# A change to a kernel

A Trainium2 kernel in raw Bass. Each change is traced through the code before it is run; then its result is given, and at the end why.

## The inputs

From the reference program:

~~~python
kernel_name = 'mk_cond_resid_d2_seqx_r4_56b5e0'
_drawn_inputs = setup_inputs
def setup_inputs(seed: int=0):
    np.random.seed(seed)
    _w = jnp.asarray
    def _rec_inputs():
        import jax
        import jax.numpy as jnp
        _rk = jax.random.key(seed)
        x = -0.000125 + 0.9999 * jax.random.normal(jax.random.fold_in(_rk, 1), (128, 64, 512), jnp.float32)
        _lenS = 64 - jax.random.randint(jax.random.fold_in(_rk, 7), (128,), 0, max(1, 64 // 4) + 1, jnp.int32)
        _lenS2 = 64 - jax.random.randint(jax.random.fold_in(_rk, 8), (128,), 0, max(1, 64 // 4) + 1, jnp.int32)
        cond_2048 = 0.000782532 + 0.100527 * jax.random.normal(jax.random.fold_in(_rk, 11), (128, 512), jnp.float32)
        return (x, cond_2048)
    x, cond_2048 = _rec_inputs()
    def _L0_cond_setup():
        import jax, jax.numpy as jnp
        import numpy as np
        key = jax.random.key(seed)
        k1, k2, k3 = jax.random.split(key, 3)
        B, L, D, K = (4, 1024, 512, 4)
        x = jax.random.normal(k1, (B, L, D), dtype=jnp.float32)
        w = jax.random.normal(k2, (K, 1, D), dtype=jnp.float32) * 0.1
        b = jax.random.normal(k3, (D,), dtype=jnp.float32) * 0.1
        return {'x': x, 'w': w, 'b': b}
    _L0_cond_all = _L0_cond_setup()
    _L0_cond_in = {k: v for k, v in _L0_cond_all.items() if k in ('b',)}
    del _L0_cond_all
    def _L1_cond_setup():
        import jax, jax.numpy as jnp
        import numpy as np
        B, T, D = (16, 128, 512)
        key = jax.random.key(seed)
        k0, k1, k2, k3 = jax.random.split(key, 4)
        scale = 1.0 / np.sqrt(D)
        return {'initial_state': jax.random.normal(k0, (B, D), jnp.float32), 'inputs': jax.random.normal(k1, (B, T, D), jnp.float32), 'W_ih': jax.random.normal(k2, (D, 3 * D), jnp.float32) * scale, 'W_hh': jax.random.normal(k3, (D, 3 * D), jnp.float32) * scale, 'b_ih': jnp.zeros((3 * D,), jnp.float32), 'b_hh': jnp.zeros((3 * D,), jnp.float32)}
    _L1_cond_all = _L1_cond_setup()
    _L1_cond_in = {k: v for k, v in _L1_cond_all.items() if k in ('W_ih', 'W_hh', 'b_ih', 'b_hh')}
    del _L1_cond_all
    return {'x': x, 'cond_2048': cond_2048, 'L0_cond_b': _L0_cond_in['b'], 'L1_cond_W_ih': _L1_cond_in['W_ih'], 'L1_cond_W_hh': _L1_cond_in['W_hh'], 'L1_cond_b_ih': _L1_cond_in['b_ih'], 'L1_cond_b_hh': _L1_cond_in['b_hh']}
def setup_inputs(seed=0):
    import zlib
    import numpy as np
    out = dict(_drawn_inputs(seed))
    spreads = {'L1_cond_b_ih': (0.0, 0.1), 'L1_cond_b_hh': (0.0, 0.272)}
    factors = {}
    for name, (base, spread) in spreads.items():
        noise = np.random.default_rng([zlib.crc32(name.encode()), seed]).standard_normal(out[name].shape)
        drawn = base * np.exp(spread * noise) if base else spread * noise
        out[name] = jnp.asarray(drawn.astype(out[name].dtype))
    for name, factor in factors.items():
        out[name] = (out[name] * factor).astype(out[name].dtype)
    return out
~~~

## The kernel

This version passes the check below.

~~~python
from contextlib import ExitStack
import concourse.bass as bass
from concourse import mybir
P = 128
F32 = mybir.dt.float32
F32R = mybir.dt.float32r
ALU = mybir.AluOpType
ACT = mybir.ActivationFunctionType
KW = 4
RING = 4
SLICE = 32
PIECE = 8
BANK = 512
def conv_residual_gru(
    nc: bass.Bass,
    x: bass.AP,
    taps: bass.AP,
    conv_b: bass.AP,
    w_ih: bass.AP,
    w_hh: bass.AP,
    b_ih: bass.AP,
    b_hh: bass.AP,
    out: bass.AP,
):
    B, T, D = x.shape
    K = taps.shape[0]
    NG = w_ih.shape[1]
    assert B == P and 2 * T == P and NG == 3 * D and D == 4 * P == BANK and K >= T and taps.shape[1] == D
    KB = D // P
    CH = D // (2 * P)
    GROUPS = P // SLICE
    PIECES = SLICE // PIECE
    NPIECE = CH * GROUPS * PIECES
    QUAD = 32
    QUADS = P // QUAD
    BPAIRS = BANK // P
    NBANK = CH * P // BPAIRS
    PBANKS = PIECE // BPAIRS
    STRIPS = P // SLICE
    def x_strip(k, q):
        c, g = k // 2, k % 2 * 2 + q // 2
        return c * 2 * P + q % 2 * P + g * SLICE
    R, Z, N = 0, D, 2 * D
    GROUP_BANKS = NBANK // (CH * GROUPS)
    GCOLS = T * 2 * SLICE
    xres = nc.dram_tensor("xres", [2, KB, B, T, 2 * SLICE], F32, kind="Internal").ap()
    top = [2048]
    def place(name, cols, dtype=F32, parts=P):
        t = nc.alloc_sbuf_tensor_at(name, [parts, cols], dtype, offset=top[0])
        top[0] += cols * KW
        return t
    x0_at = top[0]
    x_sb = [place(f"x_sb{c}", B * P) for c in range(CH)]
    x1_at = x0_at + B * P * KW
    toep1_at = top[0]
    top[0] += T * P * KW
    diag_at = top[0]
    diag = [place(f"diag{n}", PIECE * P) for n in range(2)]
    conv_bias = place("conv_bias", D)
    ident = place("ident", P + T)
    window_at = top[0]
    window = place("window", P + T, F32R)
    in_matrix = place("in_matrix", T)
    taps_at = top[0]
    taps_hi, taps_lo = (place(n, CH * P, F32R) for n in ("taps_hi", "taps_lo"))
    toep0_at = top[0]
    top[0] = toep1_at
    toep_span = place("toep_span", (toep0_at - toep1_at) // KW + T * P)
    to_toep0 = (toep0_at - toep1_at) // KW
    toep = [toep_span[:, to_toep0:to_toep0 + T * P], toep_span[:, 0:T * P]]
    stage_at = top[0]
    stages = [place("stage0", GCOLS)]
    assert top[0] <= nc.SBUF_PARTITION_SIZE_BYTES - 64
    QUARTER = B // 4
    assert QUARTER * P == GCOLS
    top[0] = x1_at + 3 * GCOLS * KW
    stages.append(place("stage1", GCOLS))
    assert top[0] == toep1_at
    top[0] = x0_at
    kept = place("kept", GROUPS * GCOLS)
    top[0] = x0_at + (GROUPS - 1) * GCOLS * KW
    stages.append(place("stage2", GCOLS))
    STAGE_OF = (0, 1, 0, 2)
    assert top[0] <= x1_at
    top[0] = stage_at
    taps_sb = place("taps_sb", CH * P)
    taps_plus = place("taps_plus", CH * P)
    lag0_row = place("lag0_row", 1)
    top[0] = taps_at
    h = place("h", D)
    assert top[0] <= toep0_at
    top[0] = x0_at
    x_quads = [place(f"x_quads{n}", D) for n in range(RING)]
    xT = place("xT", D)
    bias_ih = place("bias_ih", NG)
    assert top[0] <= x0_at + GCOLS * KW
    top[0] = window_at
    x0_stored = place("x0_stored", D // 2)
    assert top[0] <= taps_at
    top[0] = toep0_at
    raw = [place(f"w_{name}_raw", KB * NG) for name in ("ih", "hh")]
    assert top[0] <= stage_at + GCOLS * KW
    top[0] = x1_at
    hi, lo = [], []
    for name in ("ih", "hh"):
        hi.append(place(f"w_{name}_hi", KB * NG, F32R))
        lo.append(place(f"w_{name}_lo", KB * NG, F32R))
    assert top[0] <= diag_at
    top[0] = diag_at
    hT_hi, hT_lo, xT_hi, xT_lo = (place(n, D, F32R) for n in ("hT_hi", "hT_lo", "xT_hi", "xT_lo"))
    x0_kept = place("x0_kept", D // 2)
    assert top[0] <= diag_at + (2 * PIECE * P + D) * KW
    top[0] = toep0_at
    xt = [place(f"xt{n}", D) for n in range(RING)]
    bias_hh, bias_rz = place("bias_hh", NG), place("bias_rz", N)
    assert top[0] <= toep0_at + KB * NG * KW
    out_t = [place(f"out_t{n}", D) for n in range(RING)]
    pre_r, pre_z, r, z, n_gate = (place(n, D) for n in ("pre_r", "pre_z", "r", "z", "n_gate"))
    new_h, new_x, reset_h, pre_n = (place(n, D) for n in ("new_h", "new_x", "reset_h", "pre_n"))
    h_less_n = place("h_less_n", D)
    assert top[0] <= stage_at + GCOLS * KW
    def stage(g):
        if g >= GROUPS:
            return kept[:, (g - GROUPS) * GCOLS:(g - GROUPS + 1) * GCOLS]
        return stages[STAGE_OF[g]][:, :]
    ctx = ExitStack()
    with ctx:
        bank = [ctx.enter_context(nc.psum_tensor(f"bank{n}", [P, BANK], F32)) for n in range(8)]
        ps_r, ps_z, ps_in, ps_hn, ps_xT, ps_hT = bank[:6]
        def sem(name):
            return ctx.enter_context(nc.semaphore(name))
        taps_loaded = sem("taps_loaded")
        lag0_row_set = sem("lag0_row_set")
        taps_plus_ready = sem("taps_plus_ready")
        taps_hi_ready = sem("taps_hi_ready")
        taps_lo_ready = sem("taps_lo_ready")
        window_ready = sem("window_ready")
        in_matrix_set = sem("in_matrix_set")
        x_loaded = [sem(f"x_loaded{c}") for c in range(CH)]
        shift_done = sem("shift_done")
        toep_even_ready = sem("toep_even_ready")
        toep_odd_ready = sem("toep_odd_ready")
        bias_loaded = sem("bias_loaded")
        diag_zeroed = sem("diag_zeroed")
        ident_set = sem("ident_set")
        diag_ready = sem("diag_ready")
        conv_done = sem("conv_done")
        stage_ready = sem("stage_ready")
        xres_stored = [sem(f"xres_stored{g}") for g in range(CH * GROUPS)]
        group1_stored = [sem(f"group1_stored{n}") for n in range(2)]
        early_stored = sem("early_stored")
        raw_loaded = [sem(f"raw_loaded_{name}") for name in ("ih", "hh")]
        w_hi_ready = sem("w_hi_ready")
        w_lo_ready = sem("w_lo_ready")
        h0_loaded = sem("h0_loaded")
        x0_stored_loaded = sem("x0_stored_loaded")
        x0_kept_ready = sem("x0_kept_ready")
        bias_ih_loaded = sem("bias_ih_loaded")
        bias_hh_loaded = sem("bias_hh_loaded")
        bias_rz_ready = sem("bias_rz_ready")
        xt_loaded = [sem(f"xt_loaded{n}") for n in range(RING)]
        x_quads_loaded = [sem(f"x_quads_loaded{n}") for n in range(RING)]
        xT0_done = sem("xT0_done")
        xT_ready = sem("xT_ready")
        xT_hi_ready = sem("xT_hi_ready")
        xT_lo_ready = sem("xT_lo_ready")
        hT_done = sem("hT_done")
        hT_hi_ready = sem("hT_hi_ready")
        hT_lo_ready = sem("hT_lo_ready")
        gi_done = sem("gi_done")
        gh_r_done = sem("gh_r_done")
        gh_n_done = sem("gh_n_done")
        gh_z_done = sem("gh_z_done")
        new_x_ready = sem("new_x_ready")
        pre_r_ready = sem("pre_r_ready")
        r_ready = sem("r_ready")
        new_h_ready = sem("new_h_ready")
        reset_h_ready = sem("reset_h_ready")
        pre_n_ready = sem("pre_n_ready")
        n_ready = sem("n_ready")
        h_less_n_ready = sem("h_less_n_ready")
        pre_z_ready = sem("pre_z_ready")
        z_ready = sem("z_ready")
        z_part_ready = sem("z_part_ready")
        h_ready = sem("h_ready")
        out_ready = sem("out_ready")
        out_stored = [sem(f"out_stored{n}") for n in range(RING)]
        ROUNDS = T // RING
        assert T % RING == 0 and ROUNDS >= 3
        def rounds(eng, first, body):
            if first:
                for u in range(RING):
                    body(0, u)
            with eng.Fori(1 if first else 0, ROUNDS - 1) as i:
                for u in range(RING):
                    body(i, u)
            for u in range(RING):
                body(ROUNDS - 1, u)
        def last(i, u):
            return not isinstance(i, bass.RuntimeValue) and i == ROUNDS - 1 and u == RING - 1
        def split_order(which):
            parts = [(k, g) for k in range(KB) for g in (R, Z, N)] if which == 0 else \
                    [(k, g) for g in (R, N, Z) for k in range(KB)]
            return [slice(k * NG + g, k * NG + g + D) for k, g in parts]
        block = ctx.enter_context(nc.Block())
        def to_toeplitz(copy, u):
            first = toep_span[:, u * P:(u + 1) * P]
            both = bass.AP(first.tensor, first.offset, [first.ap[0], [to_toep0, CH], [1, P]])
            return copy(both, bank[u % 8][:, 0:CH * P].rearrange("p (c i) -> p c i", c=CH), in_matrix[:, u:u + 1])
        def load_taps(eng, half):
            for_both = taps[K - T:K, :].rearrange("s (c h i) -> s h c i", c=CH, h=2)[:, half]
            eng.dma_start(taps_sb[half * T:(half + 1) * T, :].rearrange("s (c i) -> s c i", c=CH),
                          for_both).then_inc(taps_loaded, 16)
        @block.sync
        def _(sp):
            def load_x(c, b0, b1):
                for half in range(2):
                    ch = (2 * c + half) * P
                    sp.dma_start(
                        x_sb[c][half * T:(half + 1) * T, b0 * P:b1 * P].rearrange("s (b i) -> s b i", i=P),
                        x[b0:b1, :, ch:ch + P].rearrange("b s i -> s b i"),
                    ).then_inc(x_loaded[c], 16)
            def store_group(g):
                sp.wait_ge(stage_ready, (g + 1) * GROUP_BANKS)
                sp.dma_start(xres[g % 2, g // 2].rearrange("b u e -> b (u e)"), stage(g)).then_inc(xres_stored[g], 16)
            def store_times(g, u0, u1, done):
                columns = slice(u0 * 2 * SLICE, u1 * 2 * SLICE)
                sp.dma_start(xres[g % 2, g // 2, :, u0:u1, :].rearrange("b u e -> b (u e)"),
                             stage(g)[:, columns]).then_inc(done, 16)
            load_taps(sp, 0)
            load_x(0, 0, B)
            load_x(1, 0, 3 * QUARTER)
            store_group(0)
            sp.wait_ge(stage_ready, 2 * GROUP_BANKS)
            for n in range(2):
                store_times(1, n * T // 2, (n + 1) * T // 2, group1_stored[n])
            for n in range(2):
                sp.wait_ge(group1_stored[n], 16)
                load_x(1, 3 * QUARTER + n * QUARTER // 2, 3 * QUARTER + (n + 1) * QUARTER // 2)
            store_group(2)
            store_group(3)
            sp.wait_ge(diag_ready, NPIECE // CH)
            sp.wait_ge(xres_stored[2], 16)
            def load_weights(which, w):
                for k in range(KB):
                    for q in range(STRIPS):
                        row = k * P + q * SLICE if which else x_strip(k, q)
                        sp.dma_start(raw[which][q * SLICE:(q + 1) * SLICE, k * NG:(k + 1) * NG],
                                     w[row:row + SLICE, :]).then_inc(raw_loaded[which], 16)
            load_weights(0, w_ih)
            def load_xt(u, back):
                for g in range(2):
                    sp.dma_start(
                        xt[u][:, :].rearrange("b (k g e) -> b g k e", k=KB, g=2)[:, g],
                        xres[g, :, :, bass.ds(back, 1), :].rearrange("k b o e -> b k (o e)"),
                    ).then_inc(xt_loaded[u], 16)
            def load_x_quads(u, back):
                for q in range(QUADS):
                    g, e = q // 2, q % 2 * SLICE
                    sp.dma_start(
                        x_quads[u][q * QUAD:(q + 1) * QUAD, :].rearrange("p (w a) -> p w a", a=SLICE),
                        xres[g, :, :, bass.ds(back, 1), e:e + SLICE].rearrange("k (Q p) o a -> p (k Q) (o a)", Q=QUADS),
                    ).then_inc(x_quads_loaded[u], 16)
            sp.dma_start(h[:, :], taps).then_inc(h0_loaded, 16)
            sp.wait_ge(xres_stored[3], 16)
            for g in range(2):
                sp.dma_start(x0_stored[:, :].rearrange("b (k g e) -> b g k e", g=2, e=2 * SLICE)[:, g],
                             xres[g, 0:KB // CH, :, T - 1, :].rearrange("k b e -> b k e")).then_inc(x0_stored_loaded, 16)
            store_group(GROUPS)
            load_weights(1, w_hh)
            sp.wait_ge(xres_stored[GROUPS], 16)
            sp.wait_ge(x0_kept_ready, 1)
            sp.dma_start(bias_ih[:, :], b_ih.partition_broadcast(P)).then_inc(bias_ih_loaded, 16)
            late_groups = range(GROUPS + 1, CH * GROUPS)
            sp.wait_ge(stage_ready, NBANK)
            for g in late_groups:
                store_times(g, T - RING, T, early_stored)
            sp.wait_ge(early_stored, 16 * len(late_groups))
            load_x_quads(1, T - 2)
            sp.wait_ge(w_lo_ready, KB * 3)
            sp.dma_start(bias_hh[:, :], b_hh.partition_broadcast(P)).then_inc(bias_hh_loaded, 16)
            load_xt(0, T - 1)
            load_x_quads(2, T - 3)
            load_xt(1, T - 2)
            load_x_quads(3, T - 4)
            for t in (2, 3):
                load_xt(t, T - 1 - t)
            for g in late_groups:
                store_times(g, 0, T - RING, xres_stored[g])
            for g in late_groups:
                sp.wait_ge(xres_stored[g], 16)
            def step(i, u):
                sp.wait_ge(out_ready, i * RING + u + 1)
                t = i * RING + u
                sp.dma_start(out[:, bass.ds(t, 1), :].rearrange("b o d -> b (o d)"),
                             out_t[u][:, :]).then_inc(out_stored[u], 16)
                if isinstance(i, bass.RuntimeValue) or i < ROUNDS - 1:
                    load_xt(u, T - 1 - RING - u - i * RING)
                    load_x_quads(u, T - 1 - RING - u - i * RING)
            rounds(sp, False, step)
            for u in range(RING):
                sp.wait_ge(out_stored[u], 16 * ROUNDS)
        @block.gpsimd
        def _(pool):
            def ones_where(out, base, pattern):
                return nc.gpsimd.affine_select(out=out, in_=out, compare_op=ALU.not_equal, fill=1.0, base=base,
                                               pattern=pattern, channel_multiplier=1)
            nc.gpsimd.memset(lag0_row[:, :], 0.0).then_inc(lag0_row_set, 1)
            for n in range(2):
                pool.wait_ge(lag0_row_set, n + 1)
                ones_where(lag0_row[:, :], 1 - (n + 1) * T, [[0, 1]]).then_inc(lag0_row_set, 1)
            nc.gpsimd.memset(ident[:, :], 0.0).then_inc(ident_set, 1)
            pool.wait_ge(ident_set, 1)
            ones_where(ident[:, :], 0, [[-1, P + T]]).then_inc(ident_set, 1)
            nc.gpsimd.memset(in_matrix[:, :], 1.0).then_inc(in_matrix_set, 1)
            pool.wait_ge(in_matrix_set, 1)
            nc.gpsimd.affine_select(out=in_matrix[0:T, :], in_=in_matrix[0:T, :], compare_op=ALU.is_ge, fill=0.0,
                                    base=T - 1, pattern=[[-1, T]], channel_multiplier=-1).then_inc(in_matrix_set, 1)
            pool.wait_ge(in_matrix_set, 2)
            for n in range(2):
                nc.gpsimd.memset(diag[n][:, :], 0.0).then_inc(diag_zeroed, 1)
            pool.wait_ge(bias_ih_loaded, 16)
            pool.wait_ge(bias_hh_loaded, 16)
            nc.gpsimd.tensor_tensor(bias_rz[:, :], bias_ih[:, 0:N], bias_hh[:, 0:N], ALU.add).then_inc(bias_rz_ready, 1)
        @block.scalar
        def _(act):
            load_taps(act, 1)
            act.dma_start(conv_bias[:, :], conv_b.partition_broadcast(P)).then_inc(bias_loaded, 16)
            act.wait_ge(ident_set, 2)
            nc.scalar.activation(window[:, :], ident[:, :], ACT.Copy).then_inc(window_ready, 1)
            act.wait_ge(taps_plus_ready, CH)
            nc.scalar.activation(taps_hi[:, :], taps_plus[:, :], ACT.Copy).then_inc(taps_hi_ready, 1)
            act.wait_ge(in_matrix_set, 2)
            for u in range(0, T, 2):
                act.wait_ge(shift_done, u + 1)
                to_toeplitz(lambda o, i, m: nc.scalar.activation(o, i, ACT.Identity, scale=m),
                            u).then_inc(toep_even_ready, 1)
            act.wait_ge(diag_zeroed, 2)
            for p in range(NPIECE):
                c, i0 = p // (NPIECE // CH), p % (NPIECE // CH) * PIECE
                if p == 0:
                    act.wait_ge(toep_even_ready, T // 2)
                    act.wait_ge(toep_odd_ready, T // 2)
                if p >= 2:
                    act.wait_ge(conv_done, (p - 1) * PBANKS)
                for half in range(2):
                    rows = slice(half * T, (half + 1) * T)
                    m = nc.scalar.activation(
                        diag[p % 2][rows, :].rearrange("s (i h u) -> s i h u", i=PIECE, h=2)[:, :, half, :],
                        toep[c][rows].rearrange("s (u i) -> s i u", u=T)[:, i0:i0 + PIECE, :], ACT.Copy)
                m.then_inc(diag_ready, 1)
            act.wait_ge(conv_done, NBANK)
            for which in range(2):
                act.wait_ge(raw_loaded[which], 16 * KB * STRIPS)
                for n, cols in enumerate(split_order(which)):
                    nc.scalar.activation(hi[which][:, cols], raw[which][:, cols], ACT.Copy).then_inc(w_hi_ready, 1)
                    if which == 0 and n == 2:
                        act.wait_ge(xT0_done, 1)
                        nc.scalar.activation(xT_hi[:, :], ps_xT[:, :], ACT.Copy).then_inc(xT_hi_ready, 1)
                        act.wait_ge(hT_done, 1)
                        nc.scalar.activation(hT_hi[:, :], ps_hT[:, :], ACT.Copy).then_inc(hT_hi_ready, 1)
            def step(i, u):
                t = i * RING + u
                act.wait_ge(pre_r_ready, t + 1)
                nc.scalar.activation(r[:, :], pre_r[:, :], ACT.Sigmoid).then_inc(r_ready, 1)
                if not last(i, u):
                    act.wait_ge(xT_ready, t + 1)
                    nc.scalar.activation(xT_hi[:, :], xT[:, :], ACT.Copy).then_inc(xT_hi_ready, 1)
                act.wait_ge(pre_n_ready, t + 1)
                nc.scalar.activation(n_gate[:, :], pre_n[:, :], ACT.Tanh).then_inc(n_ready, 1)
                act.wait_ge(pre_z_ready, t + 1)
                nc.scalar.activation(z[:, :], pre_z[:, :], ACT.Sigmoid).then_inc(z_ready, 1)
                if not last(i, u):
                    act.wait_ge(hT_done, t + 2)
                    nc.scalar.activation(hT_hi[:, :], ps_hT[:, :], ACT.Copy).then_inc(hT_hi_ready, 1)
            rounds(act, False, step)
        @block.vector
        def _(dve):
            dve.wait_ge(taps_loaded, 16 * 2)
            dve.wait_ge(lag0_row_set, 3)
            for c in range(CH):
                nc.vector.tensor_scalar(taps_plus[:, (1 - c) * P:(2 - c) * P], taps_sb[:, c * P:(c + 1) * P],
                                        lag0_row[:, 0:1], None, ALU.add).then_inc(taps_plus_ready, 1)
            dve.wait_ge(taps_hi_ready, 1)
            nc.vector.tensor_tensor(taps_lo[:, :], taps_plus[:, :], taps_hi[:, :].bitcast(F32),
                                    ALU.subtract).then_inc(taps_lo_ready, 1)
            dve.wait_ge(in_matrix_set, 2)
            for u in range(1, T, 2):
                dve.wait_ge(shift_done, u + 1)
                to_toeplitz(lambda o, i, m: nc.vector.tensor_scalar(o, i, m, None, ALU.mult),
                            u).then_inc(toep_odd_ready, 1)
            dve.wait_ge(bias_loaded, 16)
            def low_part(lo_out, full, hi_in, hi_ready, lo_ready, count):
                dve.wait_ge(hi_ready, count)
                nc.vector.tensor_tensor(lo_out[:, :], full[:, :], hi_in[:, :].bitcast(F32),
                                        ALU.subtract).then_inc(lo_ready, 1)
            for m in range(NBANK):
                g, i0 = m // GROUP_BANKS, m % GROUP_BANKS * BPAIRS
                c = g // GROUPS
                dve.wait_ge(conv_done, m + 1)
                if i0 == 0 and g == 2:
                    dve.wait_ge(xres_stored[0], 16)
                if i0 == 0 and g == GROUPS - 1:
                    dve.wait_ge(conv_done, (g + 1) * GROUP_BANKS)
                if i0 == 0 and g == CH * GROUPS - 1:
                    dve.wait_ge(xres_stored[GROUPS - 1], 16)
                i1 = (g % GROUPS) * SLICE + i0
                bias = conv_bias[:, c * 2 * P:(c + 1) * 2 * P].rearrange("b (h i) -> b i h", h=2)
                nc.vector.tensor_tensor(
                    stage(g).rearrange("b (u h i) -> b i h u", h=2, i=SLICE)[:, i0:i0 + BPAIRS],
                    bank[m % 8][:, :].rearrange("b (i h u) -> b i h u", i=BPAIRS, h=2),
                    bias[:, i1:i1 + BPAIRS, :].unsqueeze(3).to_broadcast([P, BPAIRS, 2, T]),
                    ALU.add,
                ).then_inc(stage_ready, 1)
            dve.wait_ge(stage_ready, NBANK)
            nc.vector.tensor_copy(
                x0_kept[:, :].rearrange("b (g e) -> b g e", g=GROUPS),
                kept[:, :].rearrange("b (g u e) -> b g u e", g=GROUPS, u=T)[:, :, T - 1, :],
            ).then_inc(x0_kept_ready, 1)
            for which in range(2):
                for n, cols in enumerate(split_order(which)):
                    dve.wait_ge(w_hi_ready, which * KB * 3 + n + 1)
                    nc.vector.tensor_tensor(lo[which][:, cols], raw[which][:, cols], hi[which][:, cols].bitcast(F32),
                                            ALU.subtract).then_inc(w_lo_ready, 1)
                    if which == 0 and n == 2:
                        low_part(xT_lo, ps_xT, xT_hi, xT_hi_ready, xT_lo_ready, 1)
                    if which == 0 and n == 5:
                        low_part(hT_lo, ps_hT, hT_hi, hT_hi_ready, hT_lo_ready, 1)
            def step(i, u):
                t = i * RING + u
                dve.wait_ge(gi_done, t + 1)
                nc.vector.tensor_tensor(new_x[:, :], ps_in[:, :], bias_ih[:, N:NG], ALU.add).then_inc(new_x_ready, 1)
                if not last(i, u):
                    nxt = (u + 1) % RING
                    dve.wait_ge(x_quads_loaded[nxt], 16 * QUADS * (i + 1))
                    dve.wait_ge(xT_lo_ready, t + 1)
                    nc.vector.transpose(xT[:, :], x_quads[nxt][:, :]).then_inc(xT_ready, 1)
                if not isinstance(i, bass.RuntimeValue) and i == 0 and u == 0:
                    dve.wait_ge(bias_rz_ready, 1)
                dve.wait_ge(gh_r_done, t + 1)
                nc.vector.tensor_tensor(pre_r[:, :], ps_r[:, :], bias_rz[:, R:R + D], ALU.add).then_inc(pre_r_ready, 1)
                if not last(i, u):
                    low_part(xT_lo, xT, xT_hi, xT_hi_ready, xT_lo_ready, t + 2)
                dve.wait_ge(gh_n_done, t + 1)
                nc.vector.tensor_tensor(new_h[:, :], ps_hn[:, :], bias_hh[:, N:NG], ALU.add).then_inc(new_h_ready, 1)
                dve.wait_ge(new_h_ready, t + 1)
                dve.wait_ge(r_ready, t + 1)
                nc.vector.tensor_tensor(reset_h[:, :], new_h[:, :], r[:, :], ALU.mult).then_inc(reset_h_ready, 1)
                dve.wait_ge(reset_h_ready, t + 1)
                nc.vector.tensor_tensor(pre_n[:, :], reset_h[:, :], new_x[:, :], ALU.add).then_inc(pre_n_ready, 1)
                dve.wait_ge(n_ready, t + 1)
                nc.vector.tensor_tensor(h_less_n[:, :], h[:, :], n_gate[:, :],
                                        ALU.subtract).then_inc(h_less_n_ready, 1)
                dve.wait_ge(gh_z_done, t + 1)
                nc.vector.tensor_tensor(pre_z[:, :], ps_z[:, :], bias_rz[:, Z:Z + D], ALU.add).then_inc(pre_z_ready, 1)
                dve.wait_ge(h_less_n_ready, t + 1)
                dve.wait_ge(z_ready, t + 1)
                nc.vector.tensor_tensor(h_less_n[:, :], z[:, :], h_less_n[:, :], ALU.mult).then_inc(z_part_ready, 1)
                dve.wait_ge(z_part_ready, t + 1)
                nc.vector.tensor_tensor(h[:, :], n_gate[:, :], h_less_n[:, :], ALU.add).then_inc(h_ready, 1)
                dve.wait_ge(h_ready, t + 1)
                dve.wait_ge(xt_loaded[u], 32 * (i + 1))
                if isinstance(i, bass.RuntimeValue) or i > 0:
                    dve.wait_ge(out_stored[u], 16 * i)
                for c in range(CH):
                    m = nc.vector.tensor_tensor(
                        out_t[u][:, c * 2 * P:(c + 1) * 2 * P].rearrange("b (h g i) -> b h g i", h=2, g=GROUPS),
                        xt[u][:, c * 2 * P:(c + 1) * 2 * P].rearrange("b (g h i) -> b h g i", h=2, g=GROUPS),
                        h[:, c * 2 * P:(c + 1) * 2 * P].rearrange("b (h g i) -> b h g i", h=2, g=GROUPS),
                        ALU.add)
                m.then_inc(out_ready, 1)
                if not last(i, u):
                    low_part(hT_lo, ps_hT, hT_hi, hT_hi_ready, hT_lo_ready, t + 2)
            dve.wait_ge(h0_loaded, 16)
            dve.wait_ge(bias_ih_loaded, 16)
            dve.wait_ge(w_lo_ready, 2 * KB * 3)
            rounds(dve, True, step)
        @block.tensor
        def _(pe):
            pe.wait_ge(window_ready, 1)
            pe.wait_ge(taps_lo_ready, 1)
            for u in range(T):
                if u >= 8:
                    pe.wait_ge(toep_odd_ready if u % 2 else toep_even_ready, (u - 8) // 2 + 1)
                for part in (taps_hi, taps_lo):
                    mm = nc.tensor.matmul(bank[u % 8][:, 0:CH * P], window[:, u:u + P], part[:, :],
                                          start=part is taps_hi, stop=part is taps_lo)
                mm.then_inc(shift_done, 1)
            pe.wait_ge(toep_even_ready, T // 2)
            pe.wait_ge(toep_odd_ready, T // 2)
            for p in range(NPIECE):
                c, i0 = p // (NPIECE // CH), p % (NPIECE // CH) * PIECE
                if i0 == 0:
                    pe.wait_ge(x_loaded[c], 16 * 2 * (3 if c else 1))
                pe.wait_ge(diag_ready, p + 1)
                for j in range(PIECE):
                    m = (p * PIECE + j) // BPAIRS
                    if j % BPAIRS == 0 and m >= 8:
                        pe.wait_ge(stage_ready, m - 7)
                    mm = nc.tensor.matmul(
                        bank[m % 8][:, j % BPAIRS * P:(j % BPAIRS + 1) * P],
                        x_sb[c][:, :].rearrange("s (b i) -> s i b", b=B)[:, i0 + j, :],
                        diag[p % 2][:, j * P:(j + 1) * P], start=True, stop=True)
                    if j % BPAIRS == BPAIRS - 1:
                        mm.then_inc(conv_done, 1)
            def transpose(psum, done, block_of):
                for k in range(KB):
                    mm = nc.tensor.transpose(psum[:, k * P:(k + 1) * P], block_of(k), ident[:, 0:P])
                mm.then_inc(done, 1)
            def h_block(k):
                return h[:, k * P:(k + 1) * P]
            def block_product(psum, part_hi, part_lo, which, gate, k, start, stop):
                rows = slice(k * P, (k + 1) * P)
                cols = slice(k * NG + gate, k * NG + gate + D)
                for n, (a, w) in enumerate(((part_hi, hi), (part_hi, lo), (part_lo, hi))):
                    mm = nc.tensor.matmul(psum[:, :], a[:, rows], w[which][:, cols],
                                          start=start and n == 0, stop=stop and n == 2)
                return mm
            def product(psum, part_hi, part_lo, which, gate, start, stop):
                for k in range(KB):
                    mm = block_product(psum, part_hi, part_lo, which, gate, k,
                                       start and k == 0, stop and k == KB - 1)
                return mm
            def x_product(psum, gate, stop):
                return product(psum, xT_hi, xT_lo, 0, gate, True, stop)
            def h_product(psum, gate, start):
                return product(psum, hT_hi, hT_lo, 1, gate, start, True)
            pe.wait_ge(ident_set, 2)
            pe.wait_ge(h0_loaded, 16)
            pe.wait_ge(stage_ready, NBANK - 2)
            transpose(ps_hT, hT_done, h_block)
            pe.wait_ge(stage_ready, NBANK)
            pe.wait_ge(x0_stored_loaded, 32)
            pe.wait_ge(x0_kept_ready, 1)
            transpose(ps_xT, xT0_done,
                      lambda k: (x0_stored, x0_kept)[k // 2][:, k % 2 * P:(k % 2 + 1) * P])
            pe.wait_ge(xT_lo_ready, 1)
            for k in range(KB):
                pe.wait_ge(w_lo_ready, 3 * (k + 1))
                for psum, gate, stop in ((ps_r, R, False), (ps_z, Z, False), (ps_in, N, True)):
                    mm = block_product(psum, xT_hi, xT_lo, 0, gate, k, k == 0, stop and k == KB - 1)
            mm.then_inc(gi_done, 1)
            def weights_ready(i, u, gate):
                if not isinstance(i, bass.RuntimeValue) and i == 0 and u == 0:
                    pe.wait_ge(w_lo_ready, KB * (3 + (R, N, Z).index(gate) + 1))
            def step(i, u):
                t = i * RING + u
                pe.wait_ge(hT_lo_ready, t + 1)
                weights_ready(i, u, R)
                h_product(ps_r, R, False).then_inc(gh_r_done, 1)
                weights_ready(i, u, N)
                h_product(ps_hn, N, True).then_inc(gh_n_done, 1)
                weights_ready(i, u, Z)
                h_product(ps_z, Z, False).then_inc(gh_z_done, 1)
                if not last(i, u):
                    pe.wait_ge(xT_lo_ready, t + 2)
                    pe.wait_ge(pre_r_ready, t + 1)
                    x_product(ps_r, R, False)
                    pe.wait_ge(new_x_ready, t + 1)
                    x_product(ps_in, N, True)
                    pe.wait_ge(h_ready, t + 1)
                    transpose(ps_hT, hT_done, h_block)
                    pe.wait_ge(pre_z_ready, t + 1)
                    x_product(ps_z, Z, False).then_inc(gi_done, 1)
            rounds(pe, True, step)
_INS = ["x", "cond_2048", "L0_cond_b", "L1_cond_W_ih", "L1_cond_W_hh", "L1_cond_b_ih", "L1_cond_b_hh"]
_OUTS = [((128, 64, 512), "float32")]
def kernel(**inputs):
    import numpy as _np
    import concourse.bacc as _bacc
    from concourse import mybir as _mybir
    from concourse.bass_utils import run_bass_kernel_spmd as _run
    nc = _bacc.Bacc("TRN2", target_bir_lowering=False, num_devices=1, dynamic_dma_scratch_size=1024)
    arrays, args = {}, []
    for name in _INS:
        a = _np.ascontiguousarray(inputs[name])
        arrays[f"in_{name}_dram"] = a
        args.append(nc.dram_tensor(f"in_{name}_dram", a.shape, _mybir.dt.from_np(a.dtype), kind="ExternalInput").ap())
    for i, (shape, dtype) in enumerate(_OUTS):
        dt = _mybir.dt.from_np(_np.dtype(dtype))
        args.append(nc.dram_tensor(f"out_{i}_dram", shape, dt, kind="ExternalOutput").ap())
    conv_residual_gru(nc, *args)
    r = _run(nc, [arrays], core_ids=[0])
    return r.results[0]["out_0_dram"]
~~~

## The check

Each version is built for the chip and then run in the instruction-level simulator with its race detector on. The run must end, and the outputs must be finite and agree with the reference within bounds. A version can fail by a data race, a semaphore race, a deadlock, NaN or inf, wrong values, a read of memory that it has not written, or a refusal by the build. The simulator fills memory that was never written with NaN and refuses most reads of bytes that still belong to an earlier tile.

## Change 1, to the kernel above

~~~diff
--- before.py
+++ after.py
@@ -90,7 +90,8 @@
     h = place("h", D)
     assert top[0] <= toep0_at
     top[0] = x0_at
-    x_quads = [place(f"x_quads{n}", D) for n in range(RING)]
+    x_quads1 = place("x_quads1", D)
+    bias_hh = place("bias_hh", NG)
     xT = place("xT", D)
     bias_ih = place("bias_ih", NG)
     assert top[0] <= x0_at + GCOLS * KW
@@ -112,7 +113,9 @@
     assert top[0] <= diag_at + (2 * PIECE * P + D) * KW
     top[0] = toep0_at
     xt = [place(f"xt{n}", D) for n in range(RING)]
-    bias_hh, bias_rz = place("bias_hh", NG), place("bias_rz", N)
+    x_quads0, x_quads2, x_quads3 = (place(f"x_quads{n}", D) for n in (0, 2, 3))
+    x_quads = [x_quads0, x_quads1, x_quads2, x_quads3]
+    bias_rz = place("bias_rz", N)
     assert top[0] <= toep0_at + KB * NG * KW
     out_t = [place(f"out_t{n}", D) for n in range(RING)]
     pre_r, pre_z, r, z, n_gate = (place(n, D) for n in ("pre_r", "pre_z", "r", "z", "n_gate"))
@@ -126,7 +129,8 @@
     ctx = ExitStack()
     with ctx:
         bank = [ctx.enter_context(nc.psum_tensor(f"bank{n}", [P, BANK], F32)) for n in range(8)]
-        ps_r, ps_z, ps_in, ps_hn, ps_xT, ps_hT = bank[:6]
+        ps_r, ps_z, ps_in, ps_hn, _, ps_hT = bank[:6]
+        ps_x0 = (bank[4], ps_hn)
         def sem(name):
             return ctx.enter_context(nc.semaphore(name))
         taps_loaded = sem("taps_loaded")
@@ -152,6 +156,7 @@
         raw_loaded = [sem(f"raw_loaded_{name}") for name in ("ih", "hh")]
         w_hi_ready = sem("w_hi_ready")
         w_lo_ready = sem("w_lo_ready")
+        w_lo_pool_ready = sem("w_lo_pool_ready")
         h0_loaded = sem("h0_loaded")
         x0_stored_loaded = sem("x0_stored_loaded")
         x0_kept_ready = sem("x0_kept_ready")
@@ -161,6 +166,8 @@
         xt_loaded = [sem(f"xt_loaded{n}") for n in range(RING)]
         x_quads_loaded = [sem(f"x_quads_loaded{n}") for n in range(RING)]
         xT0_done = sem("xT0_done")
+        xT0_hi_ready = sem("xT0_hi_ready")
+        xT0_lo_ready = sem("xT0_lo_ready")
         xT_ready = sem("xT_ready")
         xT_hi_ready = sem("xT_hi_ready")
         xT_lo_ready = sem("xT_lo_ready")
@@ -187,21 +194,33 @@
         out_stored = [sem(f"out_stored{n}") for n in range(RING)]
         ROUNDS = T // RING
         assert T % RING == 0 and ROUNDS >= 3
-        def rounds(eng, first, body):
-            if first:
+        def rounds(eng, peel_first, body):
+            if peel_first:
                 for u in range(RING):
                     body(0, u)
-            with eng.Fori(1 if first else 0, ROUNDS - 1) as i:
+            with eng.Fori(1 if peel_first else 0, ROUNDS - 1) as i:
                 for u in range(RING):
                     body(i, u)
             for u in range(RING):
                 body(ROUNDS - 1, u)
+        def first(i, u):
+            return not isinstance(i, bass.RuntimeValue) and i == 0 and u == 0
         def last(i, u):
             return not isinstance(i, bass.RuntimeValue) and i == ROUNDS - 1 and u == RING - 1
         def split_order(which):
             parts = [(k, g) for k in range(KB) for g in (R, Z, N)] if which == 0 else \
                     [(k, g) for g in (R, N, Z) for k in range(KB)]
-            return [slice(k * NG + g, k * NG + g + D) for k, g in parts]
+            return [(k, g, slice(k * NG + g, k * NG + g + D)) for k, g in parts]
+        def on_pool(which, k, g):
+            return (k > 0 and g == N) if which == 0 else (k >= 2 and g == Z)
+        def number(which, k, g):
+            parts = [(w, kk, gg) for w in range(which + 1) for kk, gg, _ in split_order(w)]
+            parts = parts[:parts.index((which, k, g)) + 1]
+            return sum(on_pool(*part) == on_pool(which, k, g) for part in parts)
+        LOW_DVE, LOW_POOL = number(1, 1, Z), number(1, KB - 1, Z)
+        def low_weights(eng, which, cols):
+            return eng.tensor_tensor(lo[which][:, cols], raw[which][:, cols],
+                                     hi[which][:, cols].bitcast(F32), ALU.subtract)
         block = ctx.enter_context(nc.Block())
         def to_toeplitz(copy, u):
             first = toep_span[:, u * P:(u + 1) * P]
@@ -211,6 +230,11 @@
             for_both = taps[K - T:K, :].rearrange("s (c h i) -> s h c i", c=CH, h=2)[:, half]
             eng.dma_start(taps_sb[half * T:(half + 1) * T, :].rearrange("s (c i) -> s c i", c=CH),
                           for_both).then_inc(taps_loaded, 16)
+        def store_times(eng, g, u0, u1, done):
+            columns = slice(u0 * 2 * SLICE, u1 * 2 * SLICE)
+            eng.dma_start(xres[g % 2, g // 2, :, u0:u1, :].rearrange("b u e -> b (u e)"),
+                         stage(g)[:, columns]).then_inc(done, 16)
+        late_groups = range(GROUPS + 1, CH * GROUPS)
         @block.sync
         def _(sp):
             def load_x(c, b0, b1):
@@ -223,17 +247,13 @@
             def store_group(g):
                 sp.wait_ge(stage_ready, (g + 1) * GROUP_BANKS)
                 sp.dma_start(xres[g % 2, g // 2].rearrange("b u e -> b (u e)"), stage(g)).then_inc(xres_stored[g], 16)
-            def store_times(g, u0, u1, done):
-                columns = slice(u0 * 2 * SLICE, u1 * 2 * SLICE)
-                sp.dma_start(xres[g % 2, g // 2, :, u0:u1, :].rearrange("b u e -> b (u e)"),
-                             stage(g)[:, columns]).then_inc(done, 16)
             load_taps(sp, 0)
             load_x(0, 0, B)
             load_x(1, 0, 3 * QUARTER)
             store_group(0)
             sp.wait_ge(stage_ready, 2 * GROUP_BANKS)
             for n in range(2):
-                store_times(1, n * T // 2, (n + 1) * T // 2, group1_stored[n])
+                store_times(sp, 1, n * T // 2, (n + 1) * T // 2, group1_stored[n])
             for n in range(2):
                 sp.wait_ge(group1_stored[n], 16)
                 load_x(1, 3 * QUARTER + n * QUARTER // 2, 3 * QUARTER + (n + 1) * QUARTER // 2)
@@ -270,15 +290,12 @@
             load_weights(1, w_hh)
             sp.wait_ge(xres_stored[GROUPS], 16)
             sp.wait_ge(x0_kept_ready, 1)
-            sp.dma_start(bias_ih[:, :], b_ih.partition_broadcast(P)).then_inc(bias_ih_loaded, 16)
-            late_groups = range(GROUPS + 1, CH * GROUPS)
-            sp.wait_ge(stage_ready, NBANK)
-            for g in late_groups:
-                store_times(g, T - RING, T, early_stored)
             sp.wait_ge(early_stored, 16 * len(late_groups))
             load_x_quads(1, T - 2)
-            sp.wait_ge(w_lo_ready, KB * 3)
+            sp.dma_start(bias_ih[:, :], b_ih.partition_broadcast(P)).then_inc(bias_ih_loaded, 16)
             sp.dma_start(bias_hh[:, :], b_hh.partition_broadcast(P)).then_inc(bias_hh_loaded, 16)
+            sp.wait_ge(w_lo_ready, number(0, KB - 1, Z))
+            sp.wait_ge(w_lo_pool_ready, number(0, KB - 1, N))
             load_xt(0, T - 1)
             load_x_quads(2, T - 3)
             load_xt(1, T - 2)
@@ -286,7 +303,7 @@
             for t in (2, 3):
                 load_xt(t, T - 1 - t)
             for g in late_groups:
-                store_times(g, 0, T - RING, xres_stored[g])
+                store_times(sp, g, 0, T - RING, xres_stored[g])
             for g in late_groups:
                 sp.wait_ge(xres_stored[g], 16)
             def step(i, u):
@@ -319,8 +336,15 @@
             pool.wait_ge(in_matrix_set, 2)
             for n in range(2):
                 nc.gpsimd.memset(diag[n][:, :], 0.0).then_inc(diag_zeroed, 1)
+            for which in range(2):
+                for n, (k, g, cols) in enumerate(split_order(which)):
+                    if on_pool(which, k, g):
+                        pool.wait_ge(w_hi_ready, which * KB * 3 + n + 1)
+                        low_weights(nc.gpsimd, which, cols).then_inc(w_lo_pool_ready, 1)
             pool.wait_ge(bias_ih_loaded, 16)
             pool.wait_ge(bias_hh_loaded, 16)
+            pool.wait_ge(w_lo_pool_ready, LOW_POOL)
+            pool.wait_ge(w_lo_ready, number(0, KB - 1, Z))
             nc.gpsimd.tensor_tensor(bias_rz[:, :], bias_ih[:, 0:N], bias_hh[:, 0:N], ALU.add).then_inc(bias_rz_ready, 1)
         @block.scalar
         def _(act):
@@ -349,14 +373,23 @@
                         diag[p % 2][rows, :].rearrange("s (i h u) -> s i h u", i=PIECE, h=2)[:, :, half, :],
                         toep[c][rows].rearrange("s (u i) -> s i u", u=T)[:, i0:i0 + PIECE, :], ACT.Copy)
                 m.then_inc(diag_ready, 1)
+            def x0_hi(half):
+                cols = slice(half * D // 2, (half + 1) * D // 2)
+                act.wait_ge(xT0_done, half + 1)
+                nc.scalar.activation(xT_hi[:, cols], ps_x0[half][:, 0:D // 2], ACT.Copy).then_inc(xT0_hi_ready, 1)
             act.wait_ge(conv_done, NBANK)
+            x0_hi(0)
             for which in range(2):
                 act.wait_ge(raw_loaded[which], 16 * KB * STRIPS)
-                for n, cols in enumerate(split_order(which)):
+                for n, (k, g, cols) in enumerate(split_order(which)):
                     nc.scalar.activation(hi[which][:, cols], raw[which][:, cols], ACT.Copy).then_inc(w_hi_ready, 1)
                     if which == 0 and n == 2:
-                        act.wait_ge(xT0_done, 1)
-                        nc.scalar.activation(xT_hi[:, :], ps_xT[:, :], ACT.Copy).then_inc(xT_hi_ready, 1)
+                        act.wait_ge(stage_ready, NBANK)
+                        for late in late_groups:
+                            store_times(act, late, T - RING, T, early_stored)
+                    if which == 0 and n == 4:
+                        x0_hi(1)
+                    if which == 0 and n == 6:
                         act.wait_ge(hT_done, 1)
                         nc.scalar.activation(hT_hi[:, :], ps_hT[:, :], ACT.Copy).then_inc(hT_hi_ready, 1)
             def step(i, u):
@@ -417,14 +450,20 @@
                 x0_kept[:, :].rearrange("b (g e) -> b g e", g=GROUPS),
                 kept[:, :].rearrange("b (g u e) -> b g u e", g=GROUPS, u=T)[:, :, T - 1, :],
             ).then_inc(x0_kept_ready, 1)
+            def x0_lo(half):
+                cols = slice(half * D // 2, (half + 1) * D // 2)
+                dve.wait_ge(xT0_hi_ready, half + 1)
+                nc.vector.tensor_tensor(xT_lo[:, cols], ps_x0[half][:, 0:D // 2], xT_hi[:, cols].bitcast(F32),
+                                        ALU.subtract).then_inc(xT0_lo_ready, 1)
+            x0_lo(0)
             for which in range(2):
-                for n, cols in enumerate(split_order(which)):
-                    dve.wait_ge(w_hi_ready, which * KB * 3 + n + 1)
-                    nc.vector.tensor_tensor(lo[which][:, cols], raw[which][:, cols], hi[which][:, cols].bitcast(F32),
-                                            ALU.subtract).then_inc(w_lo_ready, 1)
-                    if which == 0 and n == 2:
-                        low_part(xT_lo, ps_xT, xT_hi, xT_hi_ready, xT_lo_ready, 1)
-                    if which == 0 and n == 5:
+                for n, (k, g, cols) in enumerate(split_order(which)):
+                    if not on_pool(which, k, g):
+                        dve.wait_ge(w_hi_ready, which * KB * 3 + n + 1)
+                        low_weights(nc.vector, which, cols).then_inc(w_lo_ready, 1)
+                    if which == 0 and n == 4:
+                        x0_lo(1)
+                    if which == 0 and n == 8:
                         low_part(hT_lo, ps_hT, hT_hi, hT_hi_ready, hT_lo_ready, 1)
             def step(i, u):
                 t = i * RING + u
@@ -433,14 +472,15 @@
                 if not last(i, u):
                     nxt = (u + 1) % RING
                     dve.wait_ge(x_quads_loaded[nxt], 16 * QUADS * (i + 1))
-                    dve.wait_ge(xT_lo_ready, t + 1)
+                    if not first(i, u):
+                        dve.wait_ge(xT_lo_ready, t)
                     nc.vector.transpose(xT[:, :], x_quads[nxt][:, :]).then_inc(xT_ready, 1)
-                if not isinstance(i, bass.RuntimeValue) and i == 0 and u == 0:
+                if first(i, u):
                     dve.wait_ge(bias_rz_ready, 1)
                 dve.wait_ge(gh_r_done, t + 1)
                 nc.vector.tensor_tensor(pre_r[:, :], ps_r[:, :], bias_rz[:, R:R + D], ALU.add).then_inc(pre_r_ready, 1)
                 if not last(i, u):
-                    low_part(xT_lo, xT, xT_hi, xT_hi_ready, xT_lo_ready, t + 2)
+                    low_part(xT_lo, xT, xT_hi, xT_hi_ready, xT_lo_ready, t + 1)
                 dve.wait_ge(gh_n_done, t + 1)
                 nc.vector.tensor_tensor(new_h[:, :], ps_hn[:, :], bias_hh[:, N:NG], ALU.add).then_inc(new_h_ready, 1)
                 dve.wait_ge(new_h_ready, t + 1)
@@ -448,11 +488,11 @@
                 nc.vector.tensor_tensor(reset_h[:, :], new_h[:, :], r[:, :], ALU.mult).then_inc(reset_h_ready, 1)
                 dve.wait_ge(reset_h_ready, t + 1)
                 nc.vector.tensor_tensor(pre_n[:, :], reset_h[:, :], new_x[:, :], ALU.add).then_inc(pre_n_ready, 1)
+                dve.wait_ge(gh_z_done, t + 1)
+                nc.vector.tensor_tensor(pre_z[:, :], ps_z[:, :], bias_rz[:, Z:Z + D], ALU.add).then_inc(pre_z_ready, 1)
                 dve.wait_ge(n_ready, t + 1)
                 nc.vector.tensor_tensor(h_less_n[:, :], h[:, :], n_gate[:, :],
                                         ALU.subtract).then_inc(h_less_n_ready, 1)
-                dve.wait_ge(gh_z_done, t + 1)
-                nc.vector.tensor_tensor(pre_z[:, :], ps_z[:, :], bias_rz[:, Z:Z + D], ALU.add).then_inc(pre_z_ready, 1)
                 dve.wait_ge(h_less_n_ready, t + 1)
                 dve.wait_ge(z_ready, t + 1)
                 nc.vector.tensor_tensor(h_less_n[:, :], z[:, :], h_less_n[:, :], ALU.mult).then_inc(z_part_ready, 1)
@@ -473,7 +513,8 @@
                     low_part(hT_lo, ps_hT, hT_hi, hT_hi_ready, hT_lo_ready, t + 2)
             dve.wait_ge(h0_loaded, 16)
             dve.wait_ge(bias_ih_loaded, 16)
-            dve.wait_ge(w_lo_ready, 2 * KB * 3)
+            dve.wait_ge(w_lo_ready, LOW_DVE)
+            dve.wait_ge(w_lo_pool_ready, LOW_POOL)
             rounds(dve, True, step)
         @block.tensor
         def _(pe):
@@ -525,24 +566,32 @@
                 return product(psum, xT_hi, xT_lo, 0, gate, True, stop)
             def h_product(psum, gate, start):
                 return product(psum, hT_hi, hT_lo, 1, gate, start, True)
+            def low_weights_ready(which, k, gate):
+                pe.wait_ge(w_lo_pool_ready if on_pool(which, k, gate) else w_lo_ready, number(which, k, gate))
+            def transpose_x0(half, x0):
+                for k in range(KB // 2):
+                    mm = nc.tensor.transpose(ps_x0[half][:, k * P:(k + 1) * P], x0[:, k * P:(k + 1) * P], ident[:, 0:P])
+                mm.then_inc(xT0_done, 1)
             pe.wait_ge(ident_set, 2)
+            pe.wait_ge(x0_stored_loaded, 32)
+            pe.wait_ge(stage_ready, NBANK - 3)
+            transpose_x0(0, x0_stored)
             pe.wait_ge(h0_loaded, 16)
             pe.wait_ge(stage_ready, NBANK - 2)
             transpose(ps_hT, hT_done, h_block)
             pe.wait_ge(stage_ready, NBANK)
-            pe.wait_ge(x0_stored_loaded, 32)
             pe.wait_ge(x0_kept_ready, 1)
-            transpose(ps_xT, xT0_done,
-                      lambda k: (x0_stored, x0_kept)[k // 2][:, k % 2 * P:(k % 2 + 1) * P])
-            pe.wait_ge(xT_lo_ready, 1)
+            transpose_x0(1, x0_kept)
             for k in range(KB):
-                pe.wait_ge(w_lo_ready, 3 * (k + 1))
+                pe.wait_ge(xT0_lo_ready, k // 2 + 1)
                 for psum, gate, stop in ((ps_r, R, False), (ps_z, Z, False), (ps_in, N, True)):
+                    low_weights_ready(0, k, gate)
                     mm = block_product(psum, xT_hi, xT_lo, 0, gate, k, k == 0, stop and k == KB - 1)
             mm.then_inc(gi_done, 1)
             def weights_ready(i, u, gate):
-                if not isinstance(i, bass.RuntimeValue) and i == 0 and u == 0:
-                    pe.wait_ge(w_lo_ready, KB * (3 + (R, N, Z).index(gate) + 1))
+                if first(i, u):
+                    for k in range(KB):
+                        low_weights_ready(1, k, gate)
             def step(i, u):
                 t = i * RING + u
                 pe.wait_ge(hT_lo_ready, t + 1)
@@ -553,7 +602,7 @@
                 weights_ready(i, u, Z)
                 h_product(ps_z, Z, False).then_inc(gh_z_done, 1)
                 if not last(i, u):
-                    pe.wait_ge(xT_lo_ready, t + 2)
+                    pe.wait_ge(xT_lo_ready, t + 1)
                     pe.wait_ge(pre_r_ready, t + 1)
                     x_product(ps_r, R, False)
                     pe.wait_ge(new_x_ready, t + 1)
~~~

### Trace

1. Hunks in order.
- Placement: `x_quads1`, `bias_hh`, `xT`, `bias_ih` at `x0_at`; `x_quads0/2/3` and `bias_rz` behind `xt` at `toep0_at`.
- PSUM: `ps_xT` goes; `ps_x0 = (bank[4], ps_hn)`, banks 4 and 3.
- Semaphores: `w_lo_pool_ready`, `xT0_hi_ready`, `xT0_lo_ready` are new.
- Helpers: `first`, `on_pool`, `number`, `low_weights`; `split_order` yields triples.
- `store_times` takes an engine; the early stores move from SP to ACT.
- SP: bias loads move ahead of the weight wait, which now names two semaphores.
- Pool: takes some low parts, with two more waits before `bias_rz`.
- ACT and DVE: initial xT split into halves; hT parts move to n=6 and n=8.
- Step: the `xT_hi_ready` and `xT_lo_ready` counts fall by one; `pre_z` moves before the `n_ready` wait.
- PE: half transposes and per-block waits.

2. Space. The first overlay is 2048+6144+2048+6144 = 16384 bytes, exactly `GCOLS * KW`, so its assert holds. The second is 8192+6144+4096 = 18432, the same sum as before, under 24576. `out_t` and the gate tiles keep their addresses.

3. Does anything write the first overlay while group 4 still lives there? Bytes 2048 to 18432 are `kept` group 4. SP issues `load_x_quads(1...)`, `bias_ih` and `bias_hh` only after `sp.wait_ge(xres_stored[GROUPS], 16)` and `sp.wait_ge(x0_kept_ready, 1)`. The store and the DVE copy are therefore both finished. `xT` is first written by DVE after `bias_ih_loaded` and `x_quads_loaded[1]`, which follow those waits.

4. The numbering. `on_pool` for which 0 picks N of k=1,2,3, so 3 blocks on Pool and 9 on DVE. For which 1 it picks Z of k=2,3, so 2 and 10. Then `number(0,3,Z)`=9, `number(0,3,N)`=3, `LOW_DVE`=9+10=19, `LOW_POOL`=5. First PE trip k=0: w_lo 1 (R), 2 (Z), 3 (N). Middle trip k=2: R is 6, Z is 7, N is Pool 2. Last trip k=3: 8, 9, Pool 3. In step 0, R waits 10 to 13, N waits 14 to 17, Z waits 18, 19, then Pool 4 and 5. Each agrees with the order in which the producer increments.

5. Pool operands are SBUF only (`raw`, `hi`, `lo`), the inputs `raw` and `hi` as fp32 views, all 128 partitions. Is `lo` free when Pool writes? Pool waits `w_hi_ready`, raised by ACT after `act.wait_ge(conv_done, NBANK)`, so `x_sb[1]` and the odd-half Toeplitz data are dead. `stage1` was stored before `x_sb[1]`'s last quarter was loaded. The Trainium skill's GPSIMD page warns that Pool instructions do not order the Q7 cores against each other. Here each partition is read and written in place and `bias_rz` waits explicitly for `LOW_POOL`, so that warning is met.

6. Is the raw `w_ih` area free for `load_xt` and `load_x_quads(2)`? SP waits DVE 9 and Pool 3. Together these cover all twelve low parts, each of which waited for its own high part; Pool's third waits `w_hi_ready` 12. `bias_rz` at 194304 lies in raw ih block k=2; Pool waits its own 5 and DVE's 9. Covered.

7. The gate tiles overlap raw hh. DVE enters its steps only after `LOW_DVE` and `LOW_POOL`; ACT's `r` follows `pre_r_ready`. No reader is left behind.

8. Early stores on ACT. They read `kept` groups 5 to 7 after `act.wait_ge(stage_ready, NBANK)`. SP then waits `early_stored` 48, the full total of three DMAs, so no partial count is used. The DMA page of the Trainium skill makes the full completion count the proof of landing. The SP wait on `stage_ready` that was removed is carried by this chain: SP's later `store_times` read `kept` after it. The other groups that `load_x_quads(1)` reads: group 0 via DVE's wait before group 2, group 1 via `group1_stored`, groups 2 to 4 via `xres_stored`. Later rows wait `xres_stored[g]`.

9. PSUM. NBANK is 64. Bank 4's last use is m=60, evacuated at `stage_ready` 61 = NBANK-3, the wait before `transpose_x0(0, ...)`. Bank 5 is m=61, count 62. Bank 3 is written after count 64. Could step 0's `h_product(ps_hn...)` overrun the DVE read of bank 3? PE waits `xT0_lo_ready` 2 at k=2, raised by that very read, and DVE had waited for ACT's read. The PSUM page's bank-by-bank rule is kept: PE writes bank 5 while ACT reads bank 4. Only columns 0 to 255 are read, and two transposes of 128 columns write them.

10. `xT_hi` and `xT_lo` overlay `diag[1]`. ACT calls `x0_hi(0)` after `conv_done` 64; DVE's `x0_lo(0)` comes after `xT0_hi_ready`. `x0_kept` covers `conv_bias` only after `stage_ready` 64. Safe.

11. Can the new startup order close a cycle? ACT's `x0_hi(0)` needs PE, which needs `x0_stored_loaded` and 61 evacuations; SP's load needs `xres_stored[3]` and nothing from the weight phase. ACT at n=2 needs DVE's 64 evacuations, which precede its weight loop. ACT at n=4 needs PE's second half, hence `x0_kept_ready`, issued by DVE before `x0_lo(0)`. DVE at n=4 needs ACT's n=4; DVE at n=8 needs ACT's n=6, which needs `hT_done`. SP issues `load_weights(1)` before it waits for `early_stored`. No cycle appears.

12. Step counts. t=0: DVE skips the `xT_lo_ready` wait, transposes, ACT raises `xT_hi_ready` to 1, `low_part` waits 1, PE waits 1. t=1: DVE waits `xT_lo_ready` 1, so the former `xT` has been read by DVE and, through `xT_hi_ready`, by ACT. t=30: wait 30, then 31. t=62 raises the count to 63; t=63 is skipped by `last`. Overwriting `xT_hi` at t=0 is held by `gi_done` 1, after all initial products.

13. `pre_z` earlier. It waits `gh_z_done`, which PE raises after the R and N products with no need of `n_ready`. The old `z` reader finished, as DVE waited `z_ready` in the previous step. ACT still takes Tanh before the second Sigmoid, and `pre_n` is issued before `pre_z`, so no cycle. `h_less_n_ready` is still waited for before its use.

14. Data for new names. DVE reads `bias_hh` after `bias_rz_ready`, which Pool raises past `bias_hh_loaded`. `x_quads0` is first loaded by SP in step 0, u=0, and first awaited at u=3. `first` inside `to_toeplitz` is a local name and hides nothing needed there.

15. Weighing. No fault was found. The riskiest new access is the second half of the initial x in bank 3, closed by `pe.wait_ge(xT0_lo_ready, k // 2 + 1)`; next is `bias_hh` over group 4, closed by the `xres_stored[GROUPS]` wait. The remaining doubt is Pool's float32r output, on which the Trainium skill does not say. The forecast is a pass.

Verdict before the run: it passes the check (chance of passing: 88 in 100).

### Result

The version passed the check.

## Why change 1 passed

A near version failed with a data race:

~~~text
PsumBankConflict: PSUM bank conflict (core 0): PE WRITE(bank4) and the earlier Activation READ(bank4) both use PSUM bank 4, partitions 0-31, and nothing orders them: the earlier instruction is Activation instruction #101 and engine PE is only synchronized with Activation instructions through #100.
Prior Instruction I-568 : ACT Activation wait:S[xT0_done]>=1 out=[dt.float32r@xT_hi_81_set:[[512, 128], [1, 256]]] in=[dt.float32@bank4_set:[[512, 128], [1, 256]], 0, 1, 0] func=ActivationFunctionType.Copy  update:S[xT0_hi_ready]++1
[cut]
~~~

From that version to this one:

~~~diff
--- before.py
+++ after.py
@@ -130,5 +130,6 @@
     with ctx:
         bank = [ctx.enter_context(nc.psum_tensor(f"bank{n}", [P, BANK], F32)) for n in range(8)]
-        ps_r, ps_z, ps_in, ps_hn, ps_xT, ps_hT = bank[:6]
+        ps_r, ps_z, ps_in, ps_hn, _, ps_hT = bank[:6]
+        ps_x0 = (bank[4], ps_hn)
         def sem(name):
             return ctx.enter_context(nc.semaphore(name))
@@ -376,5 +377,5 @@
                 cols = slice(half * D // 2, (half + 1) * D // 2)
                 act.wait_ge(xT0_done, half + 1)
-                nc.scalar.activation(xT_hi[:, cols], ps_xT[:, cols], ACT.Copy).then_inc(xT0_hi_ready, 1)
+                nc.scalar.activation(xT_hi[:, cols], ps_x0[half][:, 0:D // 2], ACT.Copy).then_inc(xT0_hi_ready, 1)
             act.wait_ge(conv_done, NBANK)
             x0_hi(0)
@@ -453,5 +454,5 @@
                 cols = slice(half * D // 2, (half + 1) * D // 2)
                 dve.wait_ge(xT0_hi_ready, half + 1)
-                nc.vector.tensor_tensor(xT_lo[:, cols], ps_xT[:, cols], xT_hi[:, cols].bitcast(F32),
+                nc.vector.tensor_tensor(xT_lo[:, cols], ps_x0[half][:, 0:D // 2], xT_hi[:, cols].bitcast(F32),
                                         ALU.subtract).then_inc(xT0_lo_ready, 1)
             x0_lo(0)
@@ -570,6 +571,5 @@
             def transpose_x0(half, x0):
                 for k in range(KB // 2):
-                    col = (half * KB // 2 + k) * P
-                    mm = nc.tensor.transpose(ps_xT[:, col:col + P], x0[:, k * P:(k + 1) * P], ident[:, 0:P])
+                    mm = nc.tensor.transpose(ps_x0[half][:, k * P:(k + 1) * P], x0[:, k * P:(k + 1) * P], ident[:, 0:P])
                 mm.then_inc(xT0_done, 1)
             pe.wait_ge(ident_set, 2)
@@ -580,7 +580,7 @@
             pe.wait_ge(stage_ready, NBANK - 2)
             transpose(ps_hT, hT_done, h_block)
+            pe.wait_ge(stage_ready, NBANK)
             pe.wait_ge(x0_kept_ready, 1)
             transpose_x0(1, x0_kept)
-            pe.wait_ge(stage_ready, NBANK)
             for k in range(KB):
                 pe.wait_ge(xT0_lo_ready, k // 2 + 1)
~~~

The place most easily broken is the initial xT, now transposed in two halves at two different times. `x0_hi(0)` and `x0_lo(0)` read the first half while PE goes on to `transpose_x0(1, x0_kept)`. Nothing makes PE wait for `xT0_hi_ready`, and its first wait on `xT0_lo_ready` comes after that transpose.

In the near version both halves lay in `ps_xT`, bank 4, in disjoint columns. The message shows the PE write against the ACT read `[1, 256]` of bank 4, with PE synchronized with ACT only through #100. The cut leaves out the writer, but the second-half transpose is the only PE write of bank 4 that follows `xT0_done` 1, so it is the writer. The PSUM page states the rule: two engines must be kept apart by bank and quadrant, not by address.

Here `ps_x0 = (bank[4], ps_hn)` puts the halves in banks 4 and 3, so the unordered accesses no longer share a bank. Bank 3 was also a convolution bank; its last use there is m=59, evacuated at count 60, which the wait for `NBANK - 3` before the first transpose already covers, so the `pe.wait_ge(stage_ready, NBANK)` that now stands before the second transpose is more than bank 3 needs. Its later reuse by `h_product(ps_hn, N, True)` follows `pe.wait_ge(xT0_lo_ready, k // 2 + 1)`, which reaches 2 only after DVE, and ACT before it, have read the half. The former kernel made one transpose of all four blocks, and ACT read only after `xT0_done`.

The trace in hindsight. The forecast was right. Step 9 decided it: banks 4 and 3 are separate, bank 3's last convolution use is evacuated by count 64, and `xT0_lo_ready` 2 guards its reuse. Its remark that PE writes bank 5 while ACT reads bank 4 is true, but the pair the near run caught is the second-half transpose against that read.

Step 6's "Pool's third waits `w_hi_ready` 12" holds: the k=3 N block is index n=11. Recounted, 9, 3, 19 and 5 hold, as do 16384 and 18432 bytes. Step 13 names the wrong wait for the old `z`: its reader is DVE's own multiply, which is done by DVE's wait on `z_part_ready`; the wait on `z_ready` shows that ACT has read `pre_z`. Step 1 is loose on SP: only the `bias_hh` load moves ahead of the weight wait, as the `bias_ih` load already stood there. Neither slip touches the verdict. The pass settles, for the simulator, the doubt about Pool's float32r output; the chip was not run.

To carry over. When one PSUM result is split so that its first part is read while its second is still being written, check that the parts lie in different banks or quadrants or that the writer waits for the readers; disjoint columns of one bank and quadrant are not enough.
